# A change to a kernel

A Trainium2 kernel in raw Bass. Each change is traced through the code before it is run; then its result is given, and at the end why.

## The inputs

The reference program's inputs, by name, type and shape:

~~~text
x: float32 [4, 512, 256]
ctx_1024: float32 [4, 512, 256]
mask_BxSxS2_ik1: int32 [4, 512, 512]
L0_attn_Wk: float32 [256, 256]
L0_attn_Wq: float32 [256, 256]
L0_attn_Wv: float32 [256, 256]
L0_xattn_Wq: float32 [256, 256]
L0_xattn_bq: float32 [256]
L0_xattn_Wk: float32 [256, 256]
L0_xattn_bk: float32 [256]
L0_xattn_Wv: float32 [256, 256]
L0_xattn_bv: float32 [256]
L0_xattn_ln_gamma: float32 [256]
L0_xattn_ln_beta: float32 [256]
L0_ffn_k0: bool [512, 1024]
L0_ffn_k1: bool [1024, 1024]
L0_ffn_k2: bool [1024, 256]
L0_ffn_s0: float32 []
L0_ffn_s1: float32 []
L0_ffn_s2: float32 []
L1_attn_Wqkv: float32 [768, 256]
L1_attn_bqkv: float32 [768]
L1_attn_Wout: float32 [256, 256]
L1_attn_bout: float32 [256]
L1_attn_proj: float32 [16, 16, 64]
L1_xattn_Wi_w: float32 [8, 768]
L1_xattn_Wi_b: float32 [8]
L1_xattn_Wf_w: float32 [8, 768]
L1_xattn_Wf_b: float32 [8]
L1_xattn_gn_w: float32 [256]
L1_xattn_gn_b: float32 [256]
L1_ffn_w1: float32 [1024, 256]
L1_ffn_conv_w: float32 [1024, 1, 3]
L1_ffn_conv_b: float32 [1024]
L1_ffn_w2: float32 [256, 1024]
~~~

## The kernel

This version passes the check below. Parts that the changes do not touch are left out, as marked.

~~~python
import concourse.bass as bass
from concourse import mybir
from contextlib import ExitStack
F32 = mybir.dt.float32
BF16 = mybir.dt.bfloat16
F16 = mybir.dt.float16
I32 = mybir.dt.int32
U8 = mybir.dt.uint8
ALU = mybir.AluOpType
ACT = mybir.ActivationFunctionType
AX = mybir.AxisListType.X
P = 128
B, T, C = 4, 512, 256
NT = T // P
NC = C // P
FH = 1024
NF = FH // P
PH, PD, PM = 16, 16, 64
# ... lines 19 to 22 left out
LH, LD = 8, 32
LHT = P // LD
LV1 = LD + 1
WD = LHT * LV1
NEG = -3.0e38
EPS = 1e-5
# ... lines 29 to 32 left out
def layer(name, pace, steps):
    return [(step if step.startswith(("cross.", "sign.", "perf.")) else f"{name}.{step}", pace * took) for step, took in steps]
def attention_steps(score, product, after, among=()):
# ... lines 36 to 72 left out
def group_steps():
    steps = []
    for i in range(NT + 2):
        if i >= 2:
            steps += [(f"scale{i - 2}", 1.2)]
            steps += {1: norm_steps(0, took=(0.6, 0.5, 0.5)), 3: norm_steps(1)}.get(i - 2, [])
        if i < NT:
            steps += [(f"before{i}", 0.8)] * (i > 0) + [(f"out{i}", 1.0), (f"ratio{i}", 1.8), (f"square{i}", 1.2)]
        if 1 <= i <= NT:
            steps += [(f"var{i - 1}", 0.8), (f"pow{i - 1}", 0.4)]
# ... lines 83 to 89 stand in the diff
            + [("heads", 1.0)] + group_steps())
    + layer("quant", 1.2, [("amax0", 1.0), ("round0", 1.0), ("turn0", 0.8), ("amax1", 1.0), ("round1", 1.0), ("row1", 1.5),
                           ("turn1", 0.8)]
            + [s for j in range(NF + 1) for s in ([(f"hidden{j}", 1.3), (f"conv{j}", 1.4)]
                                                  + ([(f"top{j - 3}", 0.8)] if j >= 4 else []))]
# ... lines 95 to 104 left out
    at, due = 0.0, {}
# ... lines 106 to 126 left out
        at, n, start, due, program = waiting[i]
# ... lines 128 to 136 left out
    def wait_ge(self, sem, value):
        if self.seen.get(sem.name, 0) < value:
            self.eng.wait_ge(sem, value)
            self.seen[sem.name] = value
class Chain:
    def __init__(self, sem):
        self.sem, self.count = sem, 0
    def mark(self, ins):
        ins.then_inc(self.sem, 1)
        self.count += 1
        return self.sem, self.count
class Signal:
    def __init__(self, sem, per):
        self.sem, self.per = sem, per
    def at(self, b, i=0):
        assert 0 <= i < self.per
        return self.sem, b * self.per + i + 1
    def all(self, b):
        return self.sem, (b + 1) * self.per
class Load:
    def __init__(self, sem, group):
        self.sem, self.group = sem, group
    def all(self, b=0):
        return self.sem, 16 * self.group * (b + 1)
class Use:
    def __init__(self, bank, number, filled, emptied, free, full, read):
        self.bank, self.number, self.filled, self.emptied = bank, number, filled, emptied
        self.free, self.full, self.read = (emptied, free), (filled, full), (emptied, read)
class Banks:
    def __init__(self, banks, first, filled, emptied):
        self.banks, self.first, self.filled, self.emptied = banks, first, filled, emptied
        self.fills, self.empties, self.next, self.held = [0] * 4, [0] * 4, 0, {}
        self.uses = {}
    def use(self, key, hold=False, fills=1, empties=1):
        while self.next in self.held.values():
            self.next = (self.next + 1) % 4
        i = self.next
        self.next = (i + 1) % 4
        free = self.empties[i]
        self.fills[i] += fills
        self.empties[i] += empties
        assert key not in self.uses, key
        if hold:
            self.held[key] = i
        self.uses[key] = Use(self.banks[i], i, self.filled[i], self.emptied[i], free, self.fills[i], self.empties[i])
# ... lines 182 to 185 left out
class Region:
    def __init__(self, tensor, words):
        self.tensor, self.words, self.at = tensor, words, 0
    def cut(self, *shape, dt=F32, parts=P):
        n = 1
        for s in shape:
            n *= s
        words = n if dt in (F32, I32) else (n + 1) // 2 if dt in (BF16, F16) else (n + 3) // 4
        words = (words + 7) // 8 * 8
        assert self.at + words <= self.words, (self.at, words, self.words)
        ap = self.tensor[0:parts, self.at:self.at + words]
        self.at += words
        if dt != F32:
            ap = ap.bitcast(dt)
        ap = ap[:, 0:n]
        names = "abcde"[:len(shape)]
        if len(shape) > 1:
            ap = ap.rearrange(f"p ({' '.join(names)}) -> p {' '.join(names)}",
                              **{k: v for k, v in zip(names[1:], shape[1:])})
        return ap
    def clear(self):
        self.at = 0
# ... lines 208 to 212 left out
def build(nc, A, out, stack):
    def sb(name, shape, dt=F32):
        return stack.enter_context(nc.sbuf_tensor(name, shape, dt))
    def sem(name):
        return stack.enter_context(nc.semaphore(name))
    pe, dve, act, pool, sp = (Queue(e) for e in (nc.tensor, nc.vector, nc.scalar, nc.gpsimd, nc.sync))
    vec, sca, gps = (Chain(sem(n)) for n in ("vector_step", "scalar_step", "gpsimd_step"))
    banks = [stack.enter_context(nc.psum_tensor(f"bank{i}", [P, 512], F32)) for i in range(8)]
    filled = [sem(f"filled{i}") for i in range(8)]
    emptied = [sem(f"emptied{i}") for i in range(8)]
# ... lines 223 to 233 left out
    mlstm_block = sb("mlstm_block", [P, LHT, LV1])
# ... lines 235 to 237 left out
    wv1 = sb("wv1", [P, NC, C])
    cross_w = sb("cross_w", [P, 3, NC, C])
    wq2, wk2, wv2 = (cross_w[:, i, :, :] for i in range(3))
    columns = sb("columns", [P, 4 * NC + NF + 3 * NF + 1])
    bq2, bk2 = columns[:, 0:NC], columns[:, NC:2 * NC]
    bqkv, conv_b = columns[:, 2 * NC:4 * NC], columns[:, 4 * NC:4 * NC + NF]
    conv_w = columns[:, 4 * NC + NF:4 * NC + 4 * NF].rearrange("p (k a) -> p k a", a=3)
    gate_bias = columns[0:40, 4 * NC + 4 * NF:4 * NC + 4 * NF + 1]
    rows_all = sb("rows_all", [P, 7 * C + 3])
    bv2, gamma, beta, bv4, bout, gn_w, gn_b = (rows_all[:, i * C:(i + 1) * C] for i in range(7))
    signed = sb("signed", [P, 2])
    s_in = rows_all[:, 7 * C:7 * C + 3]
    f0w0 = sb("f0w0", [P, NC, FH], F16)
    f0w1 = sb("f0w1", [P, NF, FH], F16)
    f0w2 = sb("f0w2", [P, NF, C], F16)
# ... lines 253 to 255 left out
    wgT = sb("wgT", [P, 3 * NC, 40])
# ... lines 257 to 263 left out
    def half(n, lns):
# ... lines 265 to 268 left out
        s.ctx = sb(f"ctx{n}", [P, NT, C]) if n else None
# ... lines 270 to 275 left out
        s.small = sb(f"small{n}", [P, 256])
# ... lines 277 to 283 left out
        s.var_in = Signal(sem(f"variance{n}"), 2 * lns)
        s.rstd_made = Signal(sem(f"rstd{n}"), 2 * lns)
        s.shift_made = Signal(sem(f"shift{n}"), len(plain))
        s.normed_v = Signal(sem(f"normed_by_vector{n}"), len(plain))
        s.normed_s = Signal(sem(f"normed_by_scalar{n}"), len(plain))
        s.shifted = Signal(sem(f"residual_shifted{n}"), NT if n else 2 * NT)
        return s
    front, back = half(0, 4), half(1, 3)
# ... lines 292 to 296 left out
    memory_in, memoryT_in = Load(sem("memory_in"), 1), Load(sem("memory_turned_in"), 1)
    stored = Load(sem("stored"), 1)
    fold_in, self_in, cross_in, columns_in, rows_in = (Load(sem(f"{n}_in"), 1) for n in (
# ... lines 300 to 302 left out
    bq_scaled = Signal(sem("bq_scaled"), 1)
    sign_scale_made, signs_taken = Signal(sem("sign_scale_made"), 1), Signal(sem("signs_taken"), 1)
    sign_weights_made, later_signs_made = Signal(sem("sign_weights_made"), 1), Signal(sem("later_sign_weights_made"), 1)
    sizes_summed, abs_summed, rounded_w, gates_added = (Signal(sem(n), 1) for n in (
        "sizes_summed", "abs_summed", "weights_rounded", "gates_added"))
    padding_made = Signal(sem("padding_zeroed"), 1)
    bar2_made = Signal(sem("mask_bar_made"), NT)
    row_max = Signal(sem("row_max"), 2 * NT)
    row_inverse = Signal(sem("row_inverse"), 2 * NT)
    summed = Signal(sem("front_residual_summed"), 1)
    high_made = Signal(sem("high_part_made"), NC + 2 * NF)
    v1_ones = Signal(sem("performer_ones"), 1)
    v_spread = Signal(sem("performer_values_spread"), NC)
# ... lines 316 to 329 stand in the diff
    q1_made = Signal(sem("tokens_rounded"), 2)
    flat_made, formed, convolved, shaped, sized = (Signal(sem(n), NF) for n in ("hidden", "tap1", "convolved", "silu", "silu_size"))
    compared = Signal(sem("size_compared"), NF - 1)
    scaled_hidden = Signal(sem("hidden_scaled"), NF - 1)
    magic_added, q2_made = Signal(sem("magic_added"), NF), Signal(sem("hidden_rounded"), NF)
    w = front.work
    mask = w.cut(NT, T, dt=I32)
    bar2 = w.cut(NT, T, dt=BF16)
    a_qT, a_kT, a_v = w.cut(NC, T), w.cut(NC, T), w.cut(NT, C)
    prob, probT = w.cut(NT, T), w.cut(2, T)
# ... lines 340 to 349 left out
    p_state = w.cut(NT - 1, WIDTH)
    p_rden = w.cut(P)
    yT = front.y[:, :, :].rearrange("p t c -> p (t c)").rearrange("p (k t) -> p k t", k=NC)
    w = back.work
    gm = w.cut(2, T, parts=40)
    it, negM = gm[:, 0, :], gm[:, 1, :]
    csum, nmd = w.cut(T, parts=40), w.cut(T, parts=40)
    l_v1 = w.cut(NT, LH, LV1)
    cT = w.cut(LH, T)
    rest = w.cut(2, T)
# ... lines 360 to 373 stand in the diff
    col = {("w", t, v): ((t - 1) * (NT - 1) + v) * LH for t in range(1, NT) for v in range(t)}
    col.update({("f", t): (9 + t - 1) * LH for t in range(1, NT)})
    col.update({("e", t): (12 + t) * LH for t in range(NT)})
    N_COLS = 16 * LH
    w.clear()
    hid = w.cut(NF, T)
    flat = [w.cut(T + 2) for _ in range(4)]
    row1, top = w.cut(T), w.cut(T)
    size = [w.cut(T) for _ in range(2)]
    q1 = w.cut(NT, C, dt=BF16)
# ... lines 384 to 393 left out
    fb, bb = front.banks, back.banks
# ... lines 395 to 406 left out
    def plan_front(b):
# ... lines 408 to 427 left out
        for c in range(NC):
# ... lines 429 to 433 left out
            fb.use(("perf", b, c, "state"), empties=2)
            fb.use(("perf", b, c, "num"), hold=True, fills=0)
            fb.use(("perf", b, c, "den"), hold=True)
            for r in range(HALF):
                fb.use(("perf", b, c, "masked", r))
            fb.release(("perf", b, c, "den"))
            fb.use(("perf", b, c, "spread"))
            fb.release(("perf", b, c, "num"))
        for k in range(NC):
            fb.use(("perf", b, "out", k))
# ... lines 444 to 450 stand in the diff
        for h in range(LH):
            bb.use(("mlstm", b, "head", h))
            if h in (3, 5, 7):
                bb.use(("mlstm", b, "state", (h - 1) // 2))
        for t in range(NT):
            if t > 0:
                bb.use(("mlstm", b, "before", t))
            bb.use(("mlstm", b, "out", t))
        bb.use(("quant", b, "turn", 0))
# ... lines 460 to 475 left out
    def tensor_engine():
# ... lines 477 to 480 left out
        pe.wait_ge(*fold_in.all())
# ... lines 482 to 557 left out
        def front_half(b):
            yield "self.q"
            pe.wait_ge(*xT_in.all(b))
# ... lines 561 to 564 left out
            if b == 0:
                pe.wait_ge(*self_in.all())
# ... lines 567 to 574 left out
            def second_keys(m):
                if b == 0:
                    pe.wait_ge(*cross_in.all())
                pe.wait_ge(*ctxT_in.all(b))
# ... lines 579 to 597 left out
            pe.wait_ge(*bar2_made.all(b))
# ... lines 599 to 653 left out
            def values(p):
                yield f"perf.v{p}"
                if b == 0:
                    pe.wait_ge(*performer_in.all())
# ... lines 658 to 670 left out
            for c in range(NC):
                for kind, made, src in (("fq", "q", p_qT), ("fk", "k", p_kT)):
# ... lines 673 to 679 left out
                    for j, u in enumerate(four):
                        rows = slice(32 * j, 32 * j + 32)
                        nc.tensor.matmul(u.bank[:, :], proj[rows, c, j * P:(j + 1) * P], src[rows, c, :], start=True, stop=True,
                                         tile_position=(32 * j, 0)).then_inc(u.filled, 1)
# ... lines 684 to 691 left out
                for t in range(NT - 1):
                    for j, u in enumerate(four):
                        rows = slice(32 * j, 32 * j + 32)
                        ins = nc.tensor.matmul(u.bank[:, t * P:(t + 1) * P], p_kT[rows, c, t * P:(t + 1) * P],
                                               proj[rows, c, j * P:(j + 1) * P], start=True, stop=True,
                                               tile_position=(32 * j, 0))
# ... lines 698 to 716 left out
                def scores(j):
# ... lines 718 to 723 left out
                    for t in range(NT):
                        here = slice(t * P, (t + 1) * P)
                        for i, u in enumerate(two):
                            rows, pair = slice(PM * i, PM * i + PM), taken[2 * j + i] // 2
                            ins = nc.tensor.matmul(u.bank[:, here], kf[rows, pair, here], qf[rows, pair, here], start=(i == 0), stop=True,
                                                   tile_position=(PM * i, 0), skip_group_check=True)
# ... lines 730 to 740 left out
                def numerators(g):
                    pe.wait_ge(*v_spread.at(b, c))
                    for t in range(NT):
                        here = slice(t * P, (t + 1) * P)
                        for r in range(4 * g, 4 * g + 4):
                            h, j = taken[r], taken[r] // 2
                            ins = nc.tensor.matmul(num.bank[32 * j:32 * j + 32, here],
                                                   v_pad[:, t, h, :, :].rearrange("p a b -> p (a b)"),
                                                   inner[:, r % 4, here], start=False, stop=(g == 1),
                                                   tile_position=(0, 32 * j), skip_group_check=True)
# ... lines 751 to 761 left out
                for t in range(1, NT):
                    here = slice(t * P, (t + 1) * P)
                    for j in range(PAIRS):
                        nc.tensor.matmul(num.bank[32 * j:32 * j + 32, here],
                                         p_state[:, t - 1, 32 * j:32 * j + 32],
                                         qf[:, j, here], start=(t == 1), stop=False, tile_position=(0, 32 * j),
                                         skip_group_check=True)
                for j in range(PAIRS):
                    for t in range(1, NT):
                        nc.tensor.matmul(den.bank[32 * t:32 * t + 32, 0:P], p_sums[:, t - 1, j, :],
                                         qf[:, j, t * P:(t + 1) * P], start=(j == 0), stop=False, tile_position=(0, 32 * t),
                                         skip_group_check=True)
# ... lines 774 to 799 left out
        def back_half(b):
            for p in range(2):
# ... lines 802 to 805 left out
                pe.wait_ge(*memoryT_in.all(b))
                wait_normed(back, b, 0, p)
                to_channels(bb["mlstm", b, "xT", p], back.x, p)
            u = bb["mlstm", b, "gate"]
            pe.wait_ge(*u.free)
            for k in range(NC):
                pe.wait_ge(*bb["mlstm", b, "xT", k].read)
            if b == 0:
# ... lines 814 to 822 stand in the diff
                for u in four:
                    pe.wait_ge(*u.free)
                for t in range(NT):
                    for i in range(LHT):
                        rows = slice(LD * i, LD * i + LD)
                        ins = nc.tensor.matmul(four[i].bank[:, t * P:(t + 1) * P], back.ctxT[rows, k, t * P:(t + 1) * P],
                                               back.xT[rows, k, t * P:(t + 1) * P], start=True, stop=True,
                                               tile_position=(LD * i, 0))
# ... lines 831 to 838 left out
            pe.wait_ge(*gates_final.at(b))
# ... lines 840 to 845 left out
            for v in range(NT - 1):
                nc.tensor.matmul(per_later[:, v:NT - 1, v, :], it[0:LH, v * P:(v + 1) * P],
                                 eye8.unsqueeze(1).broadcast_to([LH, NT - 1 - v, LH]), start=False, stop=True,
                                 skip_group_check=True)
            nc.tensor.matmul(u.bank[:, 9 * LH:12 * LH], minus_ones[:, :], dM.rearrange("p c h -> p (c h)"), start=True, stop=False,
                             skip_group_check=True)
# ... lines 852 to 858 left out
            for h in range(LH):
# ... lines 860 to 870 left out
                                 start=False, stop=True).then_inc(u.filled, 1)
                if h in (3, 5, 7):
                    t = (h - 1) // 2
                    yield f"mlstm.state{t}"
# ... lines 875 to 880 stand in the diff
                        for v in range(t):
                            ins = nc.tensor.matmul(u.bank[:, k * WD:(k + 1) * WD],
                                                   kw[:, first + v, k * LHT:(k + 1) * LHT, :].rearrange("p a b -> p (a b)"),
                                                   l_v1[:, v, k * LHT:(k + 1) * LHT, :].rearrange("p a b -> p (a b)"),
                                                   start=(v == 0), stop=(v == t - 1))
                    ins.then_inc(u.filled, 1)
            for t in range(NT):
                if t > 0:
# ... lines 889 to 891 left out
                    pe.wait_ge(*bb["mlstm", b, "state", t].read)
# ... lines 893 to 899 left out
                pe.wait_ge(*memory_v.at(b))
                pe.wait_ge(*decayed.all(b))
# ... lines 902 to 932 left out
            for j in range(NF):
                yield f"quant.hidden{j}"
                if b == 0:
                    pe.wait_ge(*rounded_w.at(0))
# ... lines 937 to 945 left out
            pe.wait_ge(*compared.all(b))
# ... lines 947 to 971 left out
    def vector_engine():
# ... lines 973 to 986 left out
        for r in range(LHT):
            nc.vector.memset(mlstm_block[LD * r:LD * r + LD, r, :], float(LD) ** -0.5).then_inc(constants_by_vector, 1)
# ... lines 989 to 993 left out
        def stats(s, b, i, src, ready, p, name):
# ... lines 995 to 1004 left out
            nc.vector.tensor_scalar(s.rstd[:, two], s.mv[:, two, 1], EPS, None, ALU.add).then_inc(s.var_in.sem, 1)
# ... lines 1006 to 1017 left out
        def prep():
            yield "prep.scales"
            dve.wait_ge(*sign_in.all())
            dve.wait_ge(*rows_in.all())
# ... lines 1022 to 1042 left out
            nc.vector.tensor_reduce(sums, absum.rearrange("p (a b) -> p a b", a=2), AX, ALU.add).then_inc(abs_summed.sem, 1)
# ... lines 1044 to 1046 left out
            nc.vector.tensor_scalar(means, u.bank[:, 0:2], 1.0 / (FH * C), EPS, ALU.mult, ALU.max).then_inc(u.emptied, 1)
# ... lines 1048 to 1051 left out
            for i, (weights, rounded) in enumerate(((w1, f1w1), (w2, f1w2))):
                weights = weights.rearrange("p k n -> p (k n)")
                rounded = rounded[:, :, :].rearrange("p k n -> p (k n)")
                for q in range(4):
                    yield f"prep.round{i}{q}"
                    cut = slice(q * C * 2, (q + 1) * C * 2)
# ... lines 1058 to 1063 left out
                    if i == 1 and q == 3:
                        ins.then_inc(rounded_w.sem, 1)
            nc.vector.tensor_tensor(wgT[:, NC:2 * NC, :], wgT[:, NC:2 * NC, :], wgT[:, 2 * NC:3 * NC, :],
                                    ALU.add).then_inc(gates_added.sem, 1)
        def attention(name, b, first, causal, product):
            def scores(t):
# ... lines 1070 to 1072 left out
                nc.vector.tensor_reduce(nmax[:, t:t + 1], u.bank[:, 0:n], AX, ALU.max, negate=True).then_inc(row_max.sem, 1)
# ... lines 1074 to 1101 left out
        def front_half(b):
            self_read = [fb["self", b, "product", t].read for t in range(NT)]
            def self_product(t):
# ... lines 1105 to 1107 left out
                dve.wait_ge(*x_in[b % 2].all(b // 2))
                nc.vector.scalar_tensor_tensor(out=front.y[:, t, :], in0=u.bank[:, 0:C], scalar=rinv[:, t:t + 1],
                                               in1=fx[b % 2][:, t, :], op0=ALU.mult, op1=ALU.add).then_inc(u.emptied, 1)
# ... lines 1111 to 1115 left out
            for t in range(NT):
                yield f"cross.bar{t}"
                dve.wait_ge(*mask_in.all(b))
# ... lines 1119 to 1174 left out
            for t in range(NT):
# ... lines 1176 to 1180 left out
                nc.vector.scalar_tensor_tensor(out=front.y[:, t, :], in0=u.bank[:, 0:C], scalar=s_cols[:, 7:8],
                                               in1=fx[b % 2][:, t, :], op0=ALU.mult, op1=ALU.add).then_inc(u.emptied, 1)
# ... lines 1183 to 1186 left out
            def values(p):
# ... lines 1188 to 1190 left out
                nc.vector.tensor_tensor(
                    p_v1[:, 2 * p:2 * p + 2, :, 0:PD], u.bank[:, :].rearrange("p (j h d) -> p j h d", j=2, d=PD),
                    bv4.rearrange("p (h d) -> p h d", d=PD).unsqueeze(1).broadcast_to([P, 2, PH, PD]),
                    ALU.add).then_inc(u.emptied, 1)
            def keys(c):
                u = fb["perf", b, c, "k"]
                dve.wait_ge(*u.full)
                nc.vector.tensor_scalar(p_kT[:, c, :], u.bank[:, :], bqkv[:, NC + c:NC + c + 1], None,
                                        ALU.add).then_inc(u.emptied, 1)
# ... lines 1200 to 1205 left out
            for c in range(NC):
# ... lines 1207 to 1236 left out
                nc.vector.tensor_tensor(p_state[:, 2, :], p_state[:, 2, :], p_state[:, 1, :],
                                        ALU.add).then_inc(state_made.sem, 1)
# ... lines 1239 to 1242 left out
                for j in range(PAIRS):
# ... lines 1244 to 1249 left out
                    nc.vector.tensor_tensor(
                        inner[:, r % 4, :].rearrange("p (t q) -> p t q", t=NT),
                        u.bank[:, :].rearrange("p (t q) -> p t q", t=NT),
                        upper[:, :].unsqueeze(1).broadcast_to([P, NT, P]), ALU.mult).then_inc(u.emptied, 1)
# ... lines 1254 to 1256 left out
                nc.vector.tensor_scalar(p_rden, u.bank[:, 0:P], 1e-6, None, ALU.add).then_inc(u.emptied, 1)
                dve.wait_ge(*u.read)
                nc.vector.reciprocal(p_rden, p_rden).then_inc(den_inverse.sem, 1)
# ... lines 1260 to 1264 left out
            for i in range(2):
# ... lines 1266 to 1270 left out
                dve.wait_ge(*front.shifted.all(b))
                nc.vector.tensor_tensor(back.x[:, 2 * i:2 * i + 2, :], u.bank[:, :].rearrange("p (j c) -> p j c", j=2),
                                        fx[b % 2][:, 2 * i:2 * i + 2, :], ALU.add).then_inc(u.emptied, 1)
        def scales(a, b_, c_):
            m = vec.mark(nc.vector.tensor_scalar(b_, a, EPS, None, ALU.max))
            dve.wait_ge(*m)
            m = vec.mark(nc.vector.reciprocal(c_, b_))
            dve.wait_ge(*m)
            nc.vector.tensor_scalar(c_, c_, 127.0, None, ALU.mult).then_inc(scaled_tokens.sem, 1)
        def back_half(b):
            for p in range(2):
                yield from stats(back, b, 0, back.x, [fb["perf", b, "out", t // 2].read for t in range(NT)], p, "first.")
# ... lines 1283 to 1300 stand in the diff
            yield "mlstm.csum"
            dve.wait_ge(*m)
            m = vec.mark(nc.vector.tensor_tensor_scan(csum[0:LH, :], it[0:LH, :], it[0:LH, :], 0.0, ALU.add, ALU.bypass))
            yield "mlstm.g"
            dve.wait_ge(*m)
            nc.vector.tensor_tensor(rest[0:LH, 0, :], csum[0:LH, :], nmd[0:LH, :], ALU.subtract).then_inc(key_gates.sem, 1)
            yield "mlstm.high"
            dve.wait_ge(*key_gates.at(b))
            nc.vector.tensor_tensor_scan(negM[0:LH, :], rest[0:LH, 0, :], rest[0:LH, 0, :], -NEG, ALU.min,
                                         ALU.min).then_inc(gates_final.sem, 1)
            yield "mlstm.nmd"
            dve.wait_ge(*gates_final.at(b))
            vec.mark(nc.vector.tensor_tensor(nmd[0:LH, :], negM[0:LH, :], csum[0:LH, :], ALU.subtract))
            yield "mlstm.part2"
            dve.wait_ge(*gates_final.at(b))
# ... lines 1316 to 1318 left out
            nc.vector.tensor_copy(part2_row, rest[0:LH, :, :]).then_inc(part2.sem, 1)
            yield "mlstm.part3"
            dve.wait_ge(*part2.at(b))
            nc.vector.tensor_tensor(parts[64:64 + LH, :, :], rest[0:LH, :, :], part2_row, ALU.subtract).then_inc(part3.sem, 1)
# ... lines 1323 to 1325 left out
            for h in range(LH):
# ... lines 1327 to 1330 left out
                if h in (3, 5, 7):
                    t = (h - 1) // 2
                    yield f"mlstm.state{t}"
                    u = bb["mlstm", b, "state", t]
                    dve.wait_ge(*u.full)
                    nc.vector.tensor_tensor(
                        l_state[:, t - 1, :, :, :].rearrange("p a b d -> p a (b d)"),
                        u.bank[:, 0:NC * WD].rearrange("p (a b) -> p a b", a=NC),
                        mlstm_block[:, :, :].rearrange("p b d -> p (b d)").unsqueeze(1).broadcast_to([P, NC, WD]),
                        ALU.mult).then_inc(u.emptied, 1)
# ... lines 1341 to 1347 stand in the diff
                    ub = bb["mlstm", b, "before", t]
                    dve.wait_ge(*ub.full)
                    nc.vector.tensor_tensor(tmp, ub.bank[:, 0:LH * LV1].rearrange("p (h d) -> p h d", d=LV1),
                                            cols[:, n:n + LH].unsqueeze(2).broadcast_to([P, LH, LV1]),
# ... lines 1352 to 1354 left out
                    nc.vector.tensor_tensor(tmp, tmp, here, ALU.add).then_inc(u.emptied, 1)
                else:
                    dve.wait_ge(*u.full)
                    dve.wait_ge(*bb["mlstm", b, "cols"].read)
# ... lines 1359 to 1399 stand in the diff
                dve.wait_ge(*m)
                dve.wait_ge(*back.shifted.at(b, t))
                added[t] = vec.mark(nc.vector.tensor_tensor(back.y[:, t, :], back.y[:, t, :], back.x[:, t, :], ALU.add))
            for i in range(NT + 2):
                if i >= 2:
                    yield from scale(i - 2)
# ... lines 1406 to 1448 left out
            def convolve(j):
# ... lines 1450 to 1454 left out
                nc.vector.scalar_tensor_tensor(out=hid[:, j, :], in0=flat[i][:, 2:T + 2], scalar=conv_w[:, j, 2:3],
                                               in1=hid[:, j, :], op0=ALU.mult, op1=ALU.add).then_inc(convolved.sem, 1)
# ... lines 1457 to 1477 left out
            nc.vector.tensor_reduce(amax2, u.bank[:, :].rearrange("p (t q) -> p t q", t=NT), AX, ALU.max).then_inc(u.emptied, 1)
# ... lines 1479 to 1497 left out
            for t in range(NT):
# ... lines 1499 to 1502 left out
                nc.vector.scalar_tensor_tensor(out=back.y[:, t, :], in0=u.bank[:, 0:C], scalar=back2[:, t:t + 1],
                                               in1=back.x[:, t, :], op0=ALU.mult, op1=ALU.add).then_inc(u.emptied, 1)
# ... lines 1505 to 1511 left out
    def scalar_engine():
# ... lines 1513 to 1519 left out
        def normalize(s, b, i, src, dst, p, name):
# ... lines 1521 to 1523 left out
            nc.scalar.activation(dst[:, t, :], src[:, t, :], ACT.Identity, bias=s.shift[:, t:t + 1],
                                 scale=s.rstd[:, t:t + 1]).then_inc(s.normed_s.sem, 1)
        def prep():
            for k in range(NF):
                yield f"prep.w1{k}"
                act.wait_ge(*sign_in.all())
# ... lines 1530 to 1535 left out
            for i, (weights, unused) in enumerate(((w1, f1w1), (w2, f1w2))):
                weights, unused = (a.rearrange("p k n -> p (k n)") for a in (weights, unused[:, :, :]))
                for q in range(4):
                    yield f"prep.abs{i}{q}"
                    act.wait_ge(*others_in.all())
                    cut = slice(q * C * 2, (q + 1) * C * 2)
# ... lines 1542 to 1544 left out
        def attention(name, b, first, causal, product):
# ... lines 1546 to 1551 left out
            for i in range(NT + 2):
# ... lines 1553 to 1555 left out
                if name == "self" and i in (0, 1):
                    yield f"{name}.{AMONG[i]}"
                    if b == 0 and i == 0:
                        act.wait_ge(*columns_in.all())
# ... lines 1560 to 1562 left out
                    nc.scalar.activation(a_kT[:, i, :], u.bank[:, :], ACT.Identity, bias=bk2[:, i:i + 1]).then_inc(u.emptied, 1)
# ... lines 1564 to 1574 left out
        def front_half(b):
# ... lines 1576 to 1593 left out
            for p in range(2):
# ... lines 1595 to 1598 left out
                for m in range(NC):
                    nc.scalar.activation(a_qT[:, m, p * 2 * P:(p + 1) * 2 * P], u.bank[:, m * 2 * P:(m + 1) * 2 * P], ACT.Identity,
                                         bias=bq2[:, m:m + 1], scale=1.0 / 16).then_inc(u.emptied, 1)
# ... lines 1602 to 1629 left out
            def queries(c):
                u = fb["perf", b, c, "q"]
                act.wait_ge(*u.full)
                nc.scalar.activation(p_qT[:, c, :], u.bank[:, :], ACT.Identity, bias=bqkv[:, c:c + 1]).then_inc(u.emptied, 1)
# ... lines 1634 to 1664 left out
                nc.scalar.copy(yT[:, c, :], u.bank[:, :]).then_inc(u.emptied, 1)
        def back_half(b):
            for p in range(2):
                yield from normalize(back, b, 0, back.x, back.x, p, "first.")
# ... lines 1669 to 1676 stand in the diff
                for i in range(LHT):
                    u = bb["mlstm", b, "raw", k * LHT + i]
                    act.wait_ge(*u.full)
                    nc.scalar.activation(cT[:, k * LHT + i, :], u.bank[:, :], ACT.Copy,
                                         scale=float(LD) ** -0.5).then_inc(u.emptied, 1)
            yield "mlstm.raw0"
            raw_scores(0)
            yield "mlstm.negated"
            act.wait_ge(*key_gates.at(b))
# ... lines 1686 to 1688 left out
            act.wait_ge(*gates_final.at(b))
# ... lines 1690 to 1698 left out
            nc.scalar.activation(cols, u.bank[:, 0:N_COLS], ACT.Exp).then_inc(u.emptied, 1)
            for h in range(LH):
# ... lines 1701 to 1704 left out
                    act.wait_ge(*decayed.at(b, h - 2))
                nc.scalar.activation(decay[h % 2], u.bank[:, :], ACT.Exp).then_inc(u.emptied, 1)
            for i in range(NT + 2):
                if i in (3, 5):
# ... lines 1709 to 1719 stand in the diff
            nc.scalar.copy(row1, u.bank[:, :]).then_inc(u.emptied, 1)
            for j in range(NF + 1):
                yield f"quant.hidden{j}"
                if j < NF:
                    act.wait_ge(*bb["quant", b, "hidden", j].read)
                    act.wait_ge(*edges.at(b))
                    nc.scalar.activation(hid[:, j, :], flat[j % 4][:, 1:T + 1], ACT.Identity, bias=conv_b[:, j:j + 1],
                                         scale=conv_w[:, j, 1:2]).then_inc(formed.sem, 1)
                yield f"quant.conv{j}"
                if j >= 1:
# ... lines 1730 to 1734 left out
                    nc.scalar.activation(top if j == 1 else size[(j - 1) % 2], hid[:, j - 1, :], ACT.Abs).then_inc(sized.sem, 1)
            for j in range(NF):
                yield f"quant.q{j}"
                act.wait_ge(*(scaled_hidden.at(b, j) if j < NF - 1 else bb["quant", b, "row2"].read))
                nc.scalar.activation(hid[:, j, :], hid[:, j, :], ACT.Copy, bias=MAGIC).then_inc(magic_added.sem, 1)
# ... lines 1740 to 1744 left out
    def gpsimd_engine():
        for dst, src, pattern, compare, fill, multiplier in (
                (ident[:, :], ones[:, :], [[-1, P]], ALU.is_equal, 0.0, 1),
                (identb[:, :], ones[:, :], [[-1, P]], ALU.is_equal, 0.0, 1),
                (upper[:, :], ones[:, :], [[1, P]], ALU.is_ge, 0.0, -1),
                (bar_later[:, :], bar_later[:, :], [[-1, P]], ALU.is_ge, NEG, 1),
                (bar_upper[:, :, :], bar_upper[:, :, :], [[0, NT], [1, P]], ALU.is_ge, NEG, -1)):
# ... lines 1752 to 1776 left out
        def shift_x(s, x, row):
            for t in range(NT):
                nc.gpsimd.tensor_tensor(x[:, t, :], x[:, t, :], row[:, :], ALU.add).then_inc(s.shifted.sem, 1)
        def front_half(b):
# ... lines 1781 to 1783 left out
            if b == 0:
                pool.wait_ge(*rows_in.all())
# ... lines 1786 to 1813 left out
        def back_half(b):
            for p in range(2):
                yield from rstd(back, b, 0, p, "first.")
            yield "mlstm.xT0"
# ... lines 1818 to 1827 stand in the diff
                for v in range(t):
                    n = col["w", t, v]
                    nc.gpsimd.tensor_tensor(
                        kw[:, t * (t - 1) // 2 + v, :, :], back.ctx[:, v, :].rearrange("p (h d) -> p h d", d=LD),
                        cols[:, n:n + LH].unsqueeze(2).broadcast_to([P, LH, LD]), ALU.mult).then_inc(weighted.sem, 1)
            yield "mlstm.heads"
# ... lines 1834 to 1836 left out
            for i in range(NT + 2):
                if i in (3, 5):
                    yield from rstd(back, b, 1, i // 2 - 1, "mlstm.")
                if 1 <= i <= NT:
                    t = i - 1
                    yield f"mlstm.pow{t}"
                    pool.wait_ge(*group_var.at(b, t))
                    g = slice(t * LH, (t + 1) * LH)
                    nc.gpsimd.tensor_tensor(var[:, g], var[:, g], minus_half[:, 0:LH], ALU.pow).then_inc(group_rstd.sem, 1)
# ... lines 1846 to 1855 left out
    def sync_engine():
        def load(group, dst, src):
            nc.sync.dma_start(dst, src).then_inc(group.sem, 16)
# ... lines 1859 to 1868 left out
        for b in range(B):
# ... lines 1870 to 1890 left out
            else:
                sp.wait_ge(*weighted.all(b - 1))
                sp.wait_ge(*bb["mlstm", b - 1, "state", NT - 1].full)
# ... lines 1894 to 1908 left out
        sp.wait_ge(*stored.all(B - 1))
# ... lines 1910 to 1914 left out
def laid_out(inputs):
# ... lines 1916 to 1927 left out
    gate_bias = np.zeros((P, 1), np.float32)
# ... lines 1929 to 1962 left out
~~~

## The check

Each version is built for the chip and then run in the instruction-level simulator with its race detector on. The run must end, and the outputs must be finite and agree with the reference within bounds. A version can fail by a data race, a semaphore race, a deadlock, NaN or inf, wrong values, a read of memory that it has not written, or a refusal by the build. The simulator fills memory that was never written with NaN and refuses most reads of bytes that still belong to an earlier tile.

## Change 1, to the kernel above

~~~diff
--- before.py
+++ after.py
@@ -83,7 +83,7 @@
     return steps
 BACK_STEPS = (
     layer("first", 1.0, norm_steps(0) + norm_steps(1))
-    + layer("mlstm", 1.2, [("xT0", 2.5), ("xT1", 2.5), ("gate", 1.4), ("softplus", 3.0), ("raw0", 0.5), ("logf", 0.7), ("csum", 0.7),
+    + layer("mlstm", 1.2, [("xT0", 2.5), ("xT1", 2.5), ("centre", 0.1), ("gate", 1.4), ("softplus", 3.0), ("raw0", 0.5), ("logf", 0.7), ("csum", 0.7),
                            ("g", 0.7), ("negated", 0.1), ("high", 0.7), ("nmd", 0.7), ("part1", 1.2), ("part2", 1.8), ("part3", 1.5),
                            ("raw1", 3.4), ("cols", 6.0), ("weigh", 0.3)]
             + [s for h in range(LH) for s in [(f"head{h}", 1.2)] + ([(f"state{(h - 1) // 2}", 1.2)] if h in (3, 5, 7) else [])]
@@ -316,14 +316,14 @@
     state_made, sums_made = Signal(sem("performer_state"), NC), Signal(sem("performer_key_sums"), NC)
     used = Signal(sem("masked_scores_used"), NC * 2)
     den_inverse = Signal(sem("denominators_inverted"), NC)
-    memory_v = Signal(sem("memory_values"), 1)
-    gate_low, softplus_made, key_gates, gates_final = (Signal(sem(n), 1) for n in (
-        "log_gate_in", "softplus", "key_gates_negated", "largest_gates_negated"))
+    memory_ones, memory_v = Signal(sem("memory_ones"), 1), Signal(sem("memory_values"), 1)
+    softplus_made, key_gates, gates_final = (Signal(sem(n), 1) for n in (
+        "softplus", "key_gates_negated", "largest_gates_negated"))
     part1, part2, part2_placed, part3 = (Signal(sem(n), 1) for n in ("part1", "part2", "part2_placed", "part3"))
     diagonals = Signal(sem("max_diagonals"), 1)
     weighted = Signal(sem("keys_weighted"), NT * (NT - 1) // 2)
     decay_made, decayed = Signal(sem("decay_made"), LH), Signal(sem("scores_decayed"), LH)
-    centred, squared, group_var = (Signal(sem(n), NT) for n in ("group_centred", "group_squared", "group_variance"))
+    squared, group_var = (Signal(sem(n), NT) for n in ("group_squared", "group_variance"))
     group_rstd = Signal(sem("group_rstd"), NT)
     edges = Signal(sem("conv_edges"), 1)
     scaled_tokens = Signal(sem("token_scales"), 3)
@@ -360,14 +360,15 @@
     decay = [rest[:, i, :] for i in range(2)]
     kw = w.cut(NT * (NT - 1) // 2, LH, LD)
     l_state = w.cut(NT - 1, NC, LHT, LV1)
-    tmp = w.cut(LH, LV1)
+    tmps = [w.cut(LH, LV1), kw[:, 0:2, :, :].rearrange("p a h d -> p (a h d)")[:, 0:LH * LV1].rearrange("p (h d) -> p h d", d=LV1)]
     part2_row = w.cut(2, T, dt=BF16, parts=LH)
     cols = back.small[:, 0:16 * LH]
     dM = back.small[0:LH, 224:248].rearrange("p (c h) -> p c h", h=LH)
-    l_den, l_rden = back.small[:, 128:128 + LH], back.small[:, 144:144 + LH]
+    l_den = back.small[:, 128:128 + LH]
     G = NT * LH
     y_groups = back.y[:, :, :].rearrange("p t (h d) -> p (t h) d", d=LD)
-    mean, var = back.small[:, 160:160 + G], back.small[:, 192:192 + G]
+    v_mean, var = back.small[:, 160:160 + G], back.small[:, 192:192 + G]
+    den2 = v_mean
     sq = [rest[:, i, 0:LH * LD].rearrange("p (g d) -> p g d", d=LD) for i in range(2)]
     f_ = slice(32, 32 + LH)
     taken = [0, 3, 4, 7, 2, 1, 6, 5]
@@ -444,7 +445,7 @@
     def plan_back(b):
         for k in range(NC):
             bb.use(("mlstm", b, "xT", k))
-        bb.use(("mlstm", b, "gate"))
+        bb.use(("mlstm", b, "gate"), empties=2)
         for h in range(LH):
             bb.use(("mlstm", b, "raw", h))
         bb.use(("mlstm", b, "cols"))
@@ -814,9 +815,7 @@
                 pe.wait_ge(*gates_added.at(0))
             for k in (0, NC, 1, NC + 1):
                 src = back.xT[:, k, :] if k < NC else back.ctxT[:, k - NC, :]
-                rows = slice(64 * (k // NC), 64 * (k // NC) + 40)
-                ins = nc.tensor.matmul(u.bank[rows, :], wgT[:, k, :], src, start=(k % NC == 0), stop=(k % NC == NC - 1),
-                                       tile_position=(0, 64 * (k // NC)), skip_group_check=True)
+                ins = nc.tensor.matmul(u.bank[0:40, :], wgT[:, k, :], src, start=(k == 0), stop=(k == NC + 1))
             ins.then_inc(u.filled, 1)
             def raw_scores(k):
                 four = [bb["mlstm", b, "raw", k * LHT + i] for i in range(LHT)]
@@ -875,6 +874,7 @@
                     u = bb["mlstm", b, "state", t]
                     first = t * (t - 1) // 2
                     pe.wait_ge(*u.free)
+                    pe.wait_ge(*memory_ones.at(b))
                     pe.wait_ge(*memory_v.at(b))
                     pe.wait_ge(*weighted.at(b, first + t - 1))
                     for k in range(NC):
@@ -1283,18 +1283,26 @@
                 yield from normalize(back, b, 0, back.x, back.x, p, "first.")
             yield "mlstm.xT1"
             copy_pair(bb["mlstm", b, "xT", 1], back.xT, 1)
+            yield "mlstm.centre"
+            dve.wait_ge(*memory_in.all(b))
+            if b == 0:
+                dve.wait_ge(*rounded_w.at(0))
+            else:
+                dve.wait_ge(*bb["mlstm", b - 1, "out", NT - 1].read)
+            heads = back.ctx[:, :, :].rearrange("p t (h d) -> p (t h) d", d=LD)
+            m = vec.mark(nc.vector.tensor_reduce(v_mean, heads, AX, ALU.add))
+            dve.wait_ge(*m)
+            nc.vector.scalar_tensor_tensor(out=l_v1[:, :, :, 0:LD].rearrange("p t h d -> p (t h) d"),
+                                           in0=v_mean.unsqueeze(2).broadcast_to([P, G, LD]), scalar=-1.0 / LD, in1=heads,
+                                           op0=ALU.mult, op1=ALU.add).then_inc(memory_v.sem, 1)
             yield "mlstm.gate"
             u = bb["mlstm", b, "gate"]
             dve.wait_ge(*u.full)
             if b == 0:
                 dve.wait_ge(*columns_in.all())
-            m = vec.mark(nc.vector.tensor_scalar(nmd[0:40, :], u.bank[0:40, :], gate_bias, None, ALU.add))
-            dve.wait_ge(*m)
-            nc.vector.tensor_tensor(nmd[0:40, :], nmd[0:40, :], u.bank[64:104, :], ALU.add).then_inc(u.emptied, 1)
+            nc.vector.tensor_scalar(nmd[0:40, :], u.bank[0:40, :], gate_bias, None, ALU.add).then_inc(u.emptied, 1)
+            yield "mlstm.logf"
             dve.wait_ge(*u.read)
-            nc.vector.scalar_tensor_tensor(out=negM[f_, :], in0=nmd[f_, :], scalar=-1.0, in1=nmd[f_, :],
-                                           op0=ALU.mult, op1=ALU.min).then_inc(gate_low.sem, 1)
-            yield "mlstm.logf"
             dve.wait_ge(*softplus_made.at(b))
             m = vec.mark(nc.vector.scalar_tensor_tensor(out=it[0:LH, :], in0=nmd[f_, :], scalar=0.0, in1=it[f_, :],
                                                         op0=ALU.min, op1=ALU.subtract))
@@ -1341,7 +1349,12 @@
             weighed = [None] * NT
             def ratio(t):
                 yield f"mlstm.ratio{t}"
-                u = bb["mlstm", b, "out", t]
+                u, tmp = bb["mlstm", b, "out", t], tmps[t % 2]
+                if t >= 2:
+                    dve.wait_ge(*squared.at(b, t - 2))
+                    dve.wait_ge(*weighed[t - 2])
+                if t == 1:
+                    dve.wait_ge(*bb["mlstm", b, "state", NT - 1].full)
                 here = u.bank[:, 0:LH * LV1].rearrange("p (h d) -> p h d", d=LV1)
                 if t > 0:
                     n = col["f", t]
@@ -1359,41 +1372,34 @@
                     nc.vector.tensor_copy(tmp, here).then_inc(u.emptied, 1)
                 dve.wait_ge(*u.read)
                 n = col["e", t]
-                m = vec.mark(nc.vector.scalar_tensor_tensor(out=l_rden, in0=tmp[:, :, LD], scalar=-1.0, in1=tmp[:, :, LD],
+                yield f"mlstm.square{t}"
+                m = vec.mark(nc.vector.scalar_tensor_tensor(out=l_den, in0=tmp[:, :, LD], scalar=-1.0, in1=tmp[:, :, LD],
                                                             op0=ALU.mult, op1=ALU.max))
                 dve.wait_ge(*m)
-                m = vec.mark(nc.vector.tensor_tensor(l_den, l_rden, cols[:, n:n + LH], ALU.max))
+                m = vec.mark(nc.vector.tensor_tensor(l_den, l_den, cols[:, n:n + LH], ALU.max))
                 dve.wait_ge(*m)
-                m = vec.mark(nc.vector.tensor_scalar(l_den, l_den, 1e-6, None, ALU.add))
+                m = vec.mark(nc.vector.tensor_scalar(l_den, l_den, 1e-6, 1e18, ALU.add, ALU.min))
                 dve.wait_ge(*m)
-                m = vec.mark(nc.vector.reciprocal(l_rden, l_den))
-                dve.wait_ge(*m)
-                if b > 0:
-                    dve.wait_ge(*stored.all(b - 1))
-                m = vec.mark(nc.vector.tensor_tensor(back.y[:, t, :].rearrange("p (h d) -> p h d", d=LD), tmp[:, :, 0:LD],
-                                                     l_rden.unsqueeze(2).broadcast_to([P, LH, LD]), ALU.mult))
-                yield f"mlstm.square{t}"
-                dve.wait_ge(*m)
-                g = slice(t * LH, (t + 1) * LH)
-                m = vec.mark(nc.vector.tensor_reduce(mean[:, g], y_groups[:, g, :], AX, ALU.add))
-                dve.wait_ge(*m)
-                nc.vector.scalar_tensor_tensor(out=y_groups[:, g, :], in0=mean[:, g].unsqueeze(2).broadcast_to([P, LH, LD]),
-                                               scalar=-1.0 / LD, in1=y_groups[:, g, :],
-                                               op0=ALU.mult, op1=ALU.add).then_inc(centred.sem, 1)
-                dve.wait_ge(*centred.at(b, t))
-                weighed[t] = vec.mark(nc.vector.tensor_tensor(rest[:, t % 2, C:2 * C], back.y[:, t, :], gn_w, ALU.mult))
+                vec.mark(nc.vector.scalar_tensor_tensor(out=den2[:, t * LH:(t + 1) * LH], in0=l_den, scalar=EPS, in1=l_den, op0=ALU.mult, op1=ALU.mult))
+                weighed[t] = vec.mark(nc.vector.tensor_tensor(
+                    rest[:, t % 2, C:2 * C].rearrange("p (h d) -> p h d", d=LD), tmp[:, :, 0:LD],
+                    gn_w.rearrange("p (h d) -> p h d", d=LD), ALU.mult))
             def variance(t):
                 yield f"mlstm.var{t}"
                 g = slice(t * LH, (t + 1) * LH)
                 dve.wait_ge(*squared.at(b, t))
                 m = vec.mark(nc.vector.tensor_reduce(var[:, g], sq[t % 2], AX, ALU.add))
                 dve.wait_ge(*m)
-                nc.vector.tensor_scalar(var[:, g], var[:, g], 1.0 / LD, EPS, ALU.mult, ALU.add).then_inc(group_var.sem, 1)
+                dve.wait_ge(*weighed[t])
+                nc.vector.scalar_tensor_tensor(out=var[:, g], in0=var[:, g], scalar=1.0 / LD, in1=den2[:, g],
+                                               op0=ALU.mult, op1=ALU.add).then_inc(group_var.sem, 1)
             added = [None] * NT
             def scale(t):
                 yield f"mlstm.scale{t}"
                 dve.wait_ge(*group_rstd.at(b, t))
                 dve.wait_ge(*weighed[t])
+                if t == 0 and b > 0:
+                    dve.wait_ge(*stored.all(b - 1))
                 g = slice(t * LH, (t + 1) * LH)
                 m = vec.mark(nc.vector.tensor_tensor(y_groups[:, g, :], rest[:, t % 2, C:2 * C].rearrange("p (g d) -> p g d", d=LD),
                                                      var[:, g].unsqueeze(2).broadcast_to([P, LH, LD]), ALU.mult))
@@ -1669,8 +1675,12 @@
             yield "mlstm.xT0"
             copy_pair(bb["mlstm", b, "xT", 0], back.xT, 0)
             yield "mlstm.softplus"
-            act.wait_ge(*gate_low.at(b))
-            m = sca.mark(nc.scalar.activation(csum[f_, :], negM[f_, :], ACT.Exp))
+            u = bb["mlstm", b, "gate"]
+            act.wait_ge(*u.full)
+            act.wait_ge(*columns_in.all())
+            m = sca.mark(nc.scalar.activation(negM[f_, :], u.bank[f_, :], ACT.Abs, bias=gate_bias[f_, :]))
+            act.wait_ge(*m)
+            m = sca.mark(nc.scalar.activation(csum[f_, :], negM[f_, :], ACT.Exp, scale=-1.0))
             act.wait_ge(*m)
             nc.scalar.activation(it[f_, :], csum[f_, :], ACT.Ln, bias=one_col[f_, :]).then_inc(softplus_made.sem, 1)
             def raw_scores(k):
@@ -1709,11 +1719,10 @@
                     yield from normalize(back, b, 1, back.y, back.x, i // 2 - 1, "mlstm.")
                 if i < NT:
                     yield f"mlstm.square{i}"
-                    act.wait_ge(*centred.at(b, i))
+                    act.wait_ge(*bb["mlstm", b, "out", i].read)
                     if i >= 2:
                         act.wait_ge(*group_var.at(b, i - 2))
-                    g = slice(i * LH, (i + 1) * LH)
-                    nc.scalar.activation(sq[i % 2], y_groups[:, g, :], ACT.Square).then_inc(squared.sem, 1)
+                    nc.scalar.activation(sq[i % 2], tmps[i % 2][:, :, 0:LD], ACT.Square).then_inc(squared.sem, 1)
             yield "quant.row1"
             u = bb["quant", b, "row1"]
             act.wait_ge(*u.full)
@@ -1818,10 +1827,7 @@
             pool.wait_ge(*memory_in.all(b))
             if b == 0:
                 pool.wait_ge(*rounded_w.at(0))
-            m = gps.mark(nc.gpsimd.memset(l_v1[:, :, :, LD:LV1], 1.0))
-            for t in range(NT):
-                ins = nc.gpsimd.tensor_copy(l_v1[:, t, :, 0:LD], back.ctx[:, t, :].rearrange("p (h d) -> p h d", d=LD))
-            ins.then_inc(memory_v.sem, 1)
+            nc.gpsimd.memset(l_v1[:, :, :, LD:LV1], 1.0).then_inc(memory_ones.sem, 1)
             yield "mlstm.weigh"
             pool.wait_ge(*bb["mlstm", b, "cols"].read)
             for t in range(1, NT):
~~~

### Trace

1. The diff hunk by hunk.
 - `BACK_STEPS` gains `("centre", 0.1)`.
 - Signals: `memory_ones` is new, `gate_low` and `centred` go.
 - Buffers: `tmp` becomes `tmps`, whose second entry lies over `kw[:, 0:2]`. `l_rden` goes, `mean` becomes `v_mean`, and `den2` is the same bytes.
 - `plan_back`: the `gate` use gets `empties=2`.
 - PE gate matmuls: one group on rows 0:40. PE `state` gains a wait on `memory_ones`.
 - Vector: `centre` is new, `gate` is shortened, `ratio`, `square`, `variance` and `scale` are rewritten.
 - Scalar: `softplus` reads the gate bank, `square` reads `tmps`.
 - GpSimd: only the memset of ones remains.

2. Gate matmuls. `for k in (0, NC, 1, NC + 1)` with NC = 2 runs k = 0, 2, 1, 3. `start=(k == 0)` is true on the first trip and `stop=(k == NC + 1)` on the fourth. All four write `u.bank[0:40, :]`, 512 fp32 columns, one bank. The old code formed two sums at rows 0 and 64 and vector added them, so the single group gives the same total. `start` on the first matmul resets the accumulation bits and nothing else shares the bank. The arithmetic is right.

3. Centre. Does its write of `l_v1` meet live data? For b > 0 it waits on `out` NT-1 `.read` of b-1, after PE's last read of `l_v1`. For b = 0 it waits on `rounded_w`. It writes columns 0:LD, while the GpSimd memset writes LD:LV1, so they are disjoint. The reduction is `[P, 32, 32]` to `[P, 32]`, and `dve.wait_ge(*m)` stands before its use. The reload of `back.ctx` waits on `state` NT-1 `.full`, and PE waits on `memory_v` before that matmul, so the vector read is covered. The wait on `memory_ones` covers the ones column before the first state, and the `out` matmuls follow on PE.

4. Bank counts for `gate`. `Use` sets `self.read = (emptied, read)`, where `read` is `self.empties[i]` after adding `empties`. Call the count before gate E on bank g. Now `gate.read` = E + 2, where it was E + 1.
 Which instructions increment it? On vector: `nc.vector.tensor_scalar(nmd[0:40, :], u.bank[0:40, :], gate_bias, None, ALU.add).then_inc(u.emptied, 1)`, giving E + 1. On scalar, the new reader is `m = sca.mark(nc.scalar.activation(negM[f_, :], u.bank[f_, :], ACT.Abs, bias=gate_bias[f_, :]))`. `Chain.mark` does `ins.then_inc(self.sem, 1)`, and that semaphore is `scalar_step`, not `emptied`. The following Exp is marked on `scalar_step` too, and the Ln raises `softplus_made`. So the gate use delivers one increment where two are planned. The old version had `empties` 1 and one increment on the second vector instruction, so it balanced.

5. Can another increment make up the difference before the wait? Vector runs `yield "mlstm.logf"`, then `dve.wait_ge(*u.read)`, which needs E + 2. `Queue.wait_ge` skips it only if `seen` already holds that value, and no earlier wait on this bank has it.
 Next uses by rotation over four banks: gate on g, raw0 on g+1, raw1 on g+2, raw2 on g+3, raw3 on g. Nothing in the back banks is held in the printed plan at this point. Raw3's `free` is `self.empties[g]` = E + 2. PE's `raw_scores` does `for u in four: pe.wait_ge(*u.free)` before any of its matmuls, so PE also stops at E + 1. Scalar's evacuation of raw3, which would increment g, waits for `u.full` of raw3, which never comes.
 The left-out scalar lines 1686 to 1688 follow `act.wait_ge(*key_gates.at(b))`. `key_gates` is raised by vector after `csum`, behind the blocked wait, so an increment there could not help either. GpSimd cannot touch PSUM, per the Trainium skill's "PSUM — Partial Sum Buffer". The cycle holds at b = 0 on every schedule: vector waits for a count that only instructions behind vector and PE could raise.

6. Is there an earlier fault? After `u.full`, the vector `tensor_scalar` reads rows 0:40 and scalar's Abs reads rows 32:40 of the same bank, and neither waits for the other. That PSUM page states that ScalarE and VectorE reads of one bank and quadrant at once collide, reads included. The overlap is in quadrant 1 (rows 32 to 39). It depends on timing, and whether the simulator's detector counts two reads is not shown. It remains a possible second finding, met just before the stall.

7. Scalar writes to `negM[f_]`, `csum[f_]` and `it[f_]` at b = 0. These lie in back work, which prep may have used. Gate `full` follows PE's `gates_added` wait, and vector raises that after its last rounding in a FIFO queue. The Abs and Exp chain has waits between its links. `gate_bias[f_, :]` is partitions 32:40, matching its input, and `columns_in` is waited for. No fault here.

8. `tmps[1]` over `kw` slots 0 and 1. 264 words fit in 512. Trip t = 0 uses `tmps[0]`. Trip t = 1 waits on `state` NT-1 `.full`, and PE completes matmuls in order, so states 1 and 2 have read these slots. Trips 2 and 3 wait on `squared` and `weighed` of t-2. Scalar's `sq` write at i = 2 waits on `group_var` 0. All reuse is ordered.

9. Group arithmetic. With centred values the numerator n has zero mean over LD. The normalised result is n/d over sqrt(var(n)/d² + EPS), which is n · (var(n) + EPS·d²)^-0.5. `den2` holds EPS·d², `variance` adds it to the sum over LD, and GpSimd's pow follows. The cap 1e18 gives 1e36 · 1e-5, finite in fp32. `variance` waits on `weighed[t]`, marked after the `den2` write on the same FIFO engine. The values would be right if reached.

10. Weighing. The certain fault is the missing second increment of the gate bank's `emptied`. Vector stops at `dve.wait_ge(*u.read)` in `mlstm.logf` of batch 0 with E + 1 against E + 2, and PE stops at raw3's `free`. The unordered pair of bank reads is only possible as a reported fault. The forecast is a hang in the first back half.

Verdict before the run: it deadlocks (chance of passing: 3 in 100).

### Result

The version failed with a data race.

~~~text
PsumBankConflict: PSUM bank conflict (core 0): Activation READ(bank7) and the earlier DVE READ(bank7) both use PSUM bank 7, partitions 32-63, and nothing orders them: the earlier instruction is DVE instruction #236 and engine Activation is only synchronized with DVE instructions through #235.
Prior Instruction I-5322 : DVE TensorScalarPtr wait:S[columns_in]>=16 out=[dt.float32@work1_set+1536:[[11536, 40], [1, 512]]] in=[dt.float32@bank7_set:[[512, 40], [1, 512]], dt.float32@columns_set+40:[[41, 40], [1, 1]]] op0=AluOpType.add reverse0=False op1=AluOpType.bypass reverse1=False apply_transpose=False is_tensor_scalar_addr=False is_scalar_tensor_tensor=False is_tensor_tensor_scan=False negate_second_output=False  update:S[emptied7]++1
Current Instruction I-7849 : ACT Activation wait:S[filled7]>=1 out=[dt.float32@work1_set+369664:[[11536, 8], [1, 512]]] in=[dt.float32@bank7_set+16384:[[512, 8], [1, 512]], dt.float32@columns_set+1352:[[41, 8], [1, 1]], 1, 0] func=ActivationFunctionType.Abs  update:S[scalar_step]++1
~~~

## Trying a fix

Step 6 found it: I-5322 (DVE) and I-7849 (ACT Abs) read bank7, partitions 32-63, unordered. Steps 4 and 5 add the missing second increment. Pointing Abs at vector's biased `nmd[f_, :]` after `u.read`, with one planned emptying, cures both; ordering two bank reads would add a count.

~~~diff
--- before.py
+++ after.py
@@ -446,5 +446,5 @@
         for k in range(NC):
             bb.use(("mlstm", b, "xT", k))
-        bb.use(("mlstm", b, "gate"), empties=2)
+        bb.use(("mlstm", b, "gate"))
         for h in range(LH):
             bb.use(("mlstm", b, "raw", h))
@@ -1677,7 +1677,6 @@
             yield "mlstm.softplus"
             u = bb["mlstm", b, "gate"]
-            act.wait_ge(*u.full)
-            act.wait_ge(*columns_in.all())
-            m = sca.mark(nc.scalar.activation(negM[f_, :], u.bank[f_, :], ACT.Abs, bias=gate_bias[f_, :]))
+            act.wait_ge(*u.read)
+            m = sca.mark(nc.scalar.activation(negM[f_, :], nmd[f_, :], ACT.Abs))
             act.wait_ge(*m)
             m = sca.mark(nc.scalar.activation(csum[f_, :], negM[f_, :], ACT.Exp, scale=-1.0))
~~~

Vector is now the only reader of the gate bank, and its one increment meets the planned count, so `mlstm.logf` and raw3's `free` are released. `nmd[f_, :]` already holds the bias and is not rewritten before `softplus_made`. The later rewrite in `mlstm.nmd` touches rows 0:LH only. The remaining risk is a fault the first stop hid, likely in the reuse of `tmps`, `v_mean` or `l_v1` against left-out lines; steps 3 and 8 make that small. Chance of passing: 84 in 100.

The patched version passed the check.

The run confirms that the reported conflict is gone and that back halves complete with one planned and one delivered emptying; the patched version was not run on a chip. The patch cures the fault: Abs waits for vector's increment and reads SBUF. It gives up scalar's direct bank read, so Abs can no longer start before vector's add. The Abs on scalar and the dropped `gate_low` remain. The two hunks were not tested apart.

## Why change 1 failed

The rule comes from the Trainium skill's page "PSUM — Partial Sum Buffer": two engines must not use one bank and 32-partition quadrant at once, reads included. Before the change only vector read the gate bank, and scalar waited for `gate_low` and then read SBUF.

A chip would be harmed: the page measured ScalarE-read with VectorE-read collisions raising `PSUM_COLLISION`, mostly with wrong data, when the streams overlap. Overlap is possible here: both reads wait for the same fill, and neither waits for the other.

The trace in hindsight. Step 6 found the exact pair and then demoted it: "whether the simulator's detector counts two reads is not shown". The printed check does not say how its race detector treats two reads, but the page counts reads against reads, and that was ground enough to expect a report. "It depends on timing" was also wrong as a ranking: the missing order holds on every schedule, and neither read stands behind the vector wait in `mlstm.logf`. Step 10 thus put a later stall first, though step 6 itself says "met just before the stall".

Step 5's count stands by the code: two increments planned, one delivered, so `u.read` cannot be met. No run reached that stall. The patched version lacks the shortage, since it plans one emptying and vector delivers it.

Step 9 closes the `den2` order by the wait on `weighed[t]`, marked later on "the same FIFO engine". Both writes are also marked on `vec`, so the awaited count includes both. Step 7 leans on the same FIFO argument for the roundings before `gates_added`.

To carry over. When a change gives a PSUM bank a second reading engine in the same 32-partition quadrant, check that one read waits for the other's completion, not only for the shared fill, and rank a missing order met earlier above a stall behind it. Check as well that each planned empty has its own increment.
